# A change to a kernel

A Trainium2 kernel in Tile. Each change is traced through the code before it is run; then its result is given, and at the end why.

## The inputs

From the reference program:

~~~python
kernel_name = 'mk_macaron_d1_jaxref_r8_fdc018'
_drawn_inputs = setup_inputs
def setup_inputs(seed: int=0):
    np.random.seed(seed)
    _w = jnp.asarray
    def _L0_attn_setup():
        import jax, jax.numpy as jnp
        import numpy as np
        D_MODEL = 256
        N_HEADS = 16
        HEAD_DIM = D_MODEL // N_HEADS
        key = jax.random.key(seed)
        ks = jax.random.split(key, 5)
        b, l, d = (2, 256, D_MODEL)
        x = jax.random.normal(ks[0], (b, l, d), dtype=jnp.float32)
        s_qkv = 1.0 / np.sqrt(d)
        W_qkv = jax.random.uniform(ks[1], (3 * d, d), dtype=jnp.float32, minval=-s_qkv, maxval=s_qkv)
        b_qkv = jax.random.uniform(ks[2], (3 * d,), dtype=jnp.float32, minval=-s_qkv, maxval=s_qkv)
        W_out = jax.random.uniform(ks[3], (d, d), dtype=jnp.float32, minval=-s_qkv, maxval=s_qkv)
        b_out = jax.random.uniform(ks[4], (d,), dtype=jnp.float32, minval=-s_qkv, maxval=s_qkv)
        return {'x': x, 'W_qkv': W_qkv, 'b_qkv': b_qkv, 'W_out': W_out, 'b_out': b_out}
    _L0_attn_in = _L0_attn_setup()
    def _L0_ffn_setup():
        import jax, jax.numpy as jnp
        import numpy as np
        HIDDEN = 256
        N_EXPERTS = 8
        N_SHARED = 2
        TOP_K = 2
        MOE_FF = 176
        SHARED_FF = N_SHARED * MOE_FF
        SCALE = 2.5
        BATCH, SEQ = (2, 128)
        key = jax.random.key(seed)
        ks = jax.random.split(key, 8)
        s = 0.02
        return {'hidden_states': jax.random.normal(ks[0], (BATCH, SEQ, HIDDEN), jnp.float32), 'gate_w': jax.random.normal(ks[1], (N_EXPERTS, HIDDEN), jnp.float32) * s, 'shared_wg': jax.random.normal(ks[2], (SHARED_FF, HIDDEN), jnp.float32) * s, 'shared_wu': jax.random.normal(ks[3], (SHARED_FF, HIDDEN), jnp.float32) * s, 'shared_wd': jax.random.normal(ks[4], (HIDDEN, SHARED_FF), jnp.float32) * s, 'exp_wg': jax.random.normal(ks[5], (N_EXPERTS, MOE_FF, HIDDEN), jnp.float32) * s, 'exp_wu': jax.random.normal(ks[6], (N_EXPERTS, MOE_FF, HIDDEN), jnp.float32) * s, 'exp_wd': jax.random.normal(ks[7], (N_EXPERTS, HIDDEN, MOE_FF), jnp.float32) * s}
    _L0_ffn_in = _L0_ffn_setup()
    _d = {'L0_attn_x': _L0_attn_in['x'], 'L0_attn_W_qkv': _L0_attn_in['W_qkv'], 'L0_attn_b_qkv': _L0_attn_in['b_qkv'], 'L0_attn_W_out': _L0_attn_in['W_out'], 'L0_attn_b_out': _L0_attn_in['b_out'], 'L0_ffn_gate_w': _L0_ffn_in['gate_w'], 'L0_ffn_shared_wg': _L0_ffn_in['shared_wg'], 'L0_ffn_shared_wu': _L0_ffn_in['shared_wu'], 'L0_ffn_shared_wd': _L0_ffn_in['shared_wd'], 'L0_ffn_exp_wg': _L0_ffn_in['exp_wg'], 'L0_ffn_exp_wu': _L0_ffn_in['exp_wu'], 'L0_ffn_exp_wd': _L0_ffn_in['exp_wd']}
    _x0 = _d['L0_attn_x']
    _d['L0_attn_x'] = jax.random.normal(jax.random.fold_in(jax.random.key(seed), 1), (4, 1024, 256), dtype=_x0.dtype)
    del _x0
    return _d
def setup_inputs(seed=0):
    import zlib
    import numpy as np
    out = dict(_drawn_inputs(seed))
    spreads = {}
    factors = {'L0_ffn_shared_wg': 2.873,
     'L0_ffn_shared_wu': 2.839,
     'L0_ffn_shared_wd': 2.84,
     'L0_ffn_gate_w': 3.099,
     'L0_ffn_exp_wg': 2.689}
    for name, (base, spread) in spreads.items():
        noise = np.random.default_rng([zlib.crc32(name.encode()), seed]).standard_normal(out[name].shape)
        drawn = base * np.exp(spread * noise) if base else spread * noise
        out[name] = jnp.asarray(drawn.astype(out[name].dtype))
    for name, factor in factors.items():
        out[name] = (out[name] * factor).astype(out[name].dtype)
    return out
~~~

## The kernel

This version passes the check below. Parts that the changes do not touch are left out, as marked.

~~~python
import bisect
from functools import partial
import numpy as np
import concourse.bass as bass
import concourse.tile as tile
from concourse import mybir
from concourse.masks import make_identity
from concourse._compat import with_exitstack
F32 = mybir.dt.float32
F32R = mybir.dt.float32r
BF16 = mybir.dt.bfloat16
F16 = mybir.dt.float16
# ... lines 13 to 19 left out
B, L, D = 4, 1024, 256
T = B * L
NT = T // 128
NX = 8
FF = 176
WBLK = 2432
# ... lines 26 to 28 left out
GROUPS2 = ((0, 16), (16, 16))
# ... lines 30 to 39 left out
POOL_E = "gpsimd"
TURN = 5.0
PUT = 5.8
WEXP = 10.0
# ... lines 44 to 49 left out
AGAIN = 1
# ... lines 51 to 55 left out
AHEAD = 2
# ... lines 57 to 60 left out
LOW = NX * WBLK * 4
ROUTED = 22656
FIXED = True
def bc(ap, shape):
    return ap.to_broadcast(shape)
class Q:
    __slots__ = ("t", "needs", "tags", "eng", "after", "bufs", "mem", "act", "rush")
    def __init__(self, t, needs=(), tags=(), eng="tensor", after=(), bufs=(), mem=(), act=None, rush=0.0):
        self.t, self.needs, self.tags, self.eng, self.after, self.bufs, self.mem = t, needs, tags, eng, after, bufs, mem
        self.act, self.rush = act, rush
class Arena:
# ... lines 72 to 88 left out
    def plan(self, wants):
        blocks, got = list(self.blocks), []
        for key, n, side in wants:
# ... lines 92 to 97 left out
            bisect.insort(blocks, (at, at + n, key))
            got.append((at, at + n, key))
        return blocks, got
class Plan:
    SYNC = 0.07
    def __init__(self):
        self.clock = dict.fromkeys(("tensor", "vector", "scalar", "gpsimd", "sync"), 0.0)
        self.boxes, self.slots, self.done, self.stale, self.home, self.last = {}, [], set(), set(), {}, {}
        self.slot_of = {}
        self.table = None
        self.arena = Arena(ARENA, LOW)
    def box(self, ap):
        name = ap.tensor.name
        home = self.home.get(name)
        dims = ap.ap
        if not isinstance(ap.offset, int):
            return home[0] if home else "wexp", 0, 128, 0, 1 << 40
        step = dims[0][0] if dims[0][0] else 1
        p0, f0 = divmod(ap.offset, step) if dims[0][1] > 1 or step > 1 else (0, ap.offset)
# ... lines 117 to 119 left out
        if home:
            name, f0, f1 = home[0], f0 + home[1], f1 + home[1]
# ... lines 122 to 130 left out
    def touch(self, ap, write, t, eng):
# ... lines 132 to 136 left out
        key = (p0, p1, f0, f1, eng, write)
        bs[key] = max(t, bs.get(key, 0.0))
# ... lines 139 to 142 left out
    def take(self, want, rings):
        self.arena.blocks, ((s, e, _),) = self.arena.plan([want])
        t = max([p[2] for p in self.arena.past if p[0] < e and s < p[1]], default=0.0)
        for r in rings:
            r.base, s = s, s + r.size
            self.boxes[r.key] = {(0, 128, r.base, s, None, True): t}
            self.last[r.key] = t
    def take_part(self, want, ring):
        self.arena.blocks, ((s, e, _),) = self.arena.plan([want])
        t = max([p[2] for p in self.arena.past if p[0] < e and s < p[1]], default=0.0)
        self.boxes.setdefault(ring.key, {})[0, 128, s, e, None, True] = t
        self.last[ring.key] = max(t, self.last.get(ring.key, 0.0))
    def free(self, key, rings):
        i = next(i for i, b in enumerate(self.arena.blocks) if b[2] == key)
        s, e, _ = self.arena.blocks.pop(i)
        self.arena.past.append((s, e, max(self.last[r.key] for r in rings)))
# ... lines 159 to 176 left out
    def start(self, q):
        if any(f not in self.done for f in q.after):
            return None
        if q.mem and self.arena.plan(q.mem) is None:
# ... lines 181 to 184 left out
        for ring in q.bufs:
            if ring.base is not None:
                f0, f1 = ring.span()
                for k, b in self.boxes[ring.key].items():
                    if k[2] < f1 and f0 < k[3]:
                        t = max(t, b + self.SYNC)
        for tag in q.tags:
            free = self.open_slots(tag)
            if not free:
                return None
            t = max(t, min(s[0] for s in free) + self.SYNC)
            if tag != "d":
                room = PSUM_MAX[tag] - sum(s[2] == tag for s in self.slots)
                busy = sorted((s[0] for s in free if s[4] == tag), reverse=True)
# ... lines 199 to 201 left out
    def run(self, streams):
        live = [(g, next(g, None)) for g in streams]
        live = [x for x in live if x[1] is not None]
        while live:
# ... lines 206 to 212 left out
            assert ready, [(g.__name__, q.t, q.after, q.mem) for g, q in live]
# ... lines 214 to 221 left out
class Ordered:
    def __init__(self, tc, plan, name, pin):
        self.tc, self.plan, self.name, self.pin = tc, plan, name, pin
        self.engine, self.last = getattr(tc.nc, name), []
    def cost(self, op, outs, ins, extra):
        def free(a):
# ... lines 228 to 231 left out
        n = max(free(a) for a in outs[:1] + (ins[:1] if self.name != "tensor" else []))
        if self.name == "tensor":
# ... lines 234 to 236 left out
            if dt == F32:
                m = outs[0].ap[0][1]
                first = m > 32 or outs[0].offset // outs[0].ap[0][0] == 0
                return (4 * n / 2400.0 if first else 0.025), 0.126
            if not isinstance(ins[1].offset, int):
# ... lines 242 to 256 left out
    def __getattr__(self, op):
        f = getattr(self.engine, op)
        def call(*a, **k):
            r = f(*a, **k)
            if op == "value_load":
                self.plan.issue(self.name, 0.05, (), a[:1])
            if isinstance(r, bass.BassInstruction):
# ... lines 264 to 266 left out
                if "out" not in k:
                    outs, aps = aps[:1] + outs, aps[1:]
                ins = aps + ins
                off = k.get("in_offset")
                put = k.get("out_offset")
                for o in (off, put):
                    if o is not None:
                        ins.append(o.ap)
                cost, tail = self.cost(op, outs, ins, "bias" in k)
                if op == "activation" and a[2] in (AF.Silu, AF.Exp, AF.Sigmoid) and a[2] != self.plan.table:
                    self.plan.table = a[2]
                    self.plan.clock[self.name] += 1.283
                self.plan.issue(self.name, cost, outs, ins, tail, "dma" in op, put is not None)
                if self.pin:
                    for name in self.last[:1] if put is not None else self.last:
                        self.tc.add_manual_dep(
                            r.ins, name,
                            mybir.DependencyInfo(mybir.DependencyClass.NoSync, mybir.DependencyReason.DATA),
                            reason="order",
                        )
                    self.last = self.last + [r.ins.name] if put is not None else [r.ins.name]
            return r
        return call
class Engines:
    def __init__(self, tc, plan):
        for n in ("tensor", "vector", "scalar", "gpsimd", "sync"):
            setattr(self, n, Ordered(tc, plan, n, n in PIN))
class Ring:
    def __init__(self, net, key, shape, dt, bufs, side="hi"):
        self.net, self.key, self.shape, self.dt, self.bufs, self.side = net, key, shape, dt, bufs, side
        self.words = int(np.prod(shape[1:]))
        self.each = (self.words * mybir.dt.size(dt) + 31) // 32 * 32
        self.base, self.count, self.live, self.made = None, 0, [], {}
    @property
    def size(self):
        return self.each * self.bufs
    def view(self, i):
        i %= self.bufs
        if i not in self.made:
            at = self.base + i * self.each
            t = self.net.hand.alloc_sbuf_tensor_at(f"{self.key}_{i}", list(self.shape), self.dt, offset=self.net.arena + at)
            self.net.plan.home[t.name] = (self.key, at)
            self.made[i] = t.ap()
        return self.made[i]
    def span(self):
        at = self.base + (self.count % self.bufs) * self.each
        return at, at + self.each
    def get(self):
        assert self.base is not None, self.key
        i, self.count = self.count, self.count + 1
        if FIXED:
            return self.view(i)
        t = self.net.trial.tile(self.shape, self.dt, name=f"{self.key}_{i}")
        self.net.plan.home[t.tensor.name] = (self.key, self.base + (i % self.bufs) * self.each)
        self.live.append(t.tensor.name)
        if len(self.live) > self.bufs:
            self.net.plan.stale.add(self.live.pop(0))
        return t
    def free(self):
        self.net.plan.stale.update(self.live)
        self.base = None
class Net:
    def __init__(self, ctx, tc, ins, out):
        self.tc = tc
        self.plan = Plan()
        self.nc = Engines(tc, self.plan)
        self.ins, self.out = ins, out
        self.const = ctx.enter_context(tc.tile_pool(name="const", bufs=1))
        self.ps = ctx.enter_context(tc.tile_pool(name="ps", bufs=1, space=PSUM))
        self.dram = ctx.enter_context(tc.tile_pool(name="scratch", bufs=1, space=DRAM))
        self.banks = {}
        for i in range(SHARED + 1):
            p = self.ps.tile([128, 512], F32, name=f"bank{i}")
            slot = [0.0, p, None, i == SHARED, None]
            self.plan.slots.append(slot)
            self.plan.slot_of[p.tensor.name] = slot
        if FIXED:
            self.hand, self.arena = tc.nc, (tc.nc.sbuf_usable_end - ARENA) // 32 * 32
        else:
            self.trial = ctx.enter_context(tc.tile_pool(name="trial", bufs=1))
        self.constants()
    def psum(self, tag):
        slot = min(self.plan.open_slots(tag), key=lambda s: s[0])
        slot[2] = slot[4] = tag
        return slot[1]
    def drop(self, *ps):
        for p in ps:
            self.plan.slot_of[p.tensor.name][2] = None
    def constants(self):
# ... lines 356 to 361 left out
        nc.gpsimd.affine_select(
            out=self.lower, in_=self.ones, pattern=[[1, 128]], compare_op=ALU.is_gt,
            fill=0.0, base=0, channel_multiplier=-1,
# ... lines 365 to 367 left out
        nc.gpsimd.affine_select(
            out=self.cmask[:, 384:512], in_=self.cmask[:, 384:512], pattern=[[-1, 128]],
            compare_op=ALU.is_ge, fill=-1e30, base=0, channel_multiplier=1,
        )
        it = cp.tile([128, 128], I32, name="it")
        nc.gpsimd.iota(it, pattern=[[1, 128]], base=0, channel_multiplier=0)
# ... lines 374 to 378 left out
        nc.gpsimd.iota(ii, pattern=[[128, 2 * NT]], base=0, channel_multiplier=1)
# ... lines 380 to 383 left out
        self.before = cp.tile([128, NX, NX], F32, name="before")
        nc.vector.memset(self.before, 128.0)
        nc.gpsimd.affine_select(
            out=self.before, in_=self.before, pattern=[[1, NX], [-1, NX]], compare_op=ALU.is_gt,
            fill=0.0, base=0, channel_multiplier=0,
# ... lines 389 to 393 left out
class Phase:
    SETS = {}
    def __init__(self, net, key):
        self.net, self.key, self.nc, self.plan, self.ins = net, key, net.nc, net.plan, net.ins
# ... lines 398 to 400 left out
        for group in self.SETS.values():
            for name, spec in group.items():
                self.rings[name] = Ring(net, f"{key}.{name}", *spec)
    def f(self, *a):
        return (self.key,) + a
    def flag(self, *a):
        self.plan.done.add(self.f(*a))
# ... lines 408 to 411 left out
    def g_memory(self, group, t, after=()):
        rings = [self.rings[n] for n in self.SETS[group]]
        want = self.key + group, sum(r.size for r in rings), rings[0].side
        yield Q(t, eng="sync", after=after, mem=(want,))
        self.plan.take(want, rings)
        self.flag("mem", group)
    def free(self, group):
        rings = [self.rings[n] for n in self.SETS[group]]
        self.plan.free(self.key + group, rings)
        for r in rings:
            r.free()
        self.flag("free", group)
    def split(self, hi, lo, src, eng="vector"):
        self.nc.scalar.copy(hi, src)
        getattr(self.nc, eng).tensor_tensor(lo, src, hi.bitcast(F32), ALU.subtract)
# ... lines 427 to 433 left out
    def g_weight(self, t, key, pair, raw, width, count, flag, after=(), scale=None):
        nc = self.nc
        for i in range(count):
            yield Q(t + 0.5 * i, eng="sync", after=after, bufs=self.rg(raw))
            if i == 0:
                hi, lo = (self.sb(p) for p in pair)
            r = self.sb(raw)
            c = slice(i * width, (i + 1) * width)
            nc.sync.dma_start(r[:, 0:width], self.ins[key][:, c])
# ... lines 443 to 445 left out
            self.split(hi[:, c], lo[:, c], r[:, 0:width])
        self.w[flag] = (hi, lo)
        self.flag("w", flag)
    def turned(self, n, xns, w, gate):
        nc = self.nc
        hi = lo = None
        for k in range(2):
# ... lines 453 to 457 left out
            if k == 0:
                hi, lo = self.sb("xth"), self.sb("xtl")
            nc.scalar.copy(hi[:, k, :], p)
            nc.vector.tensor_tensor(lo[:, k, :], p, hi[:, k, :].bitcast(F32), ALU.subtract)
            self.drop(p)
        self.xt[n] = (hi, lo)
# ... lines 464 to 509 left out
def feed_sets(groups, sides, many, again, ahead):
# ... lines 511 to 513 left out
    return last | {
        "dense": dict(
# ... lines 516 to 522 left out
        "wexp": dict(wexp=([128, NX * WBLK], F32R, 1, "lo")),
        "wraw": dict(raw=([128, 608], F32, 2, sides[3])),
# ... lines 525 to 536 left out
            xg=([128, 256], F32, XG, sides[0]), gh=([128, 256], F32R, 3, sides[0]), gl=([128, 256], F32R, 3, sides[0]), rs_=([128, FF], F32, 2, sides[0]),
            hb=([128, 192], F32, 3, sides[0]), ah=([128, 128], F32R, BACK, sides[0]), al=([128, 128], F32R, BACK, sides[0]), rr=([128, 128], F32R, BACK, sides[0]),
            yo=([128, 256], F32, 3, sides[0]),
        ),
        "comb": dict(
            slot=([128, nj], I32, 2, sides[1]), goal=([128, nj], I32, 2, sides[1]), texp=([1, nj], I32, 2, sides[1]),
            wt0=([128, nt], F32, 2, sides[1]), wt1=([128, nt], F32, 2, sides[1]),
            cx=([128, many, 256], F32, ahead, sides[1]), cy=([128, many, 512], F32, 2 if again else 3, sides[1]),
        ),
    }
class FeedForward(Phase):
    def __init__(self, net, key, src, dst, base, ready, mem, late, groups, sides, many, again=0, ahead=3):
        self.SETS, self.groups, self.again, self.ahead = feed_sets(groups, sides, many, again, ahead), groups, again, ahead
        super().__init__(net, key)
        self.src, self.dst, self.base, self.many = src, dst, base, many
        self.xt, self.gu, self.hs, self.rt, self.r, self.seq, self.w, self.late = {}, {}, {}, {}, {}, [], {}, {}
        self.mid = net.dram.tile([T, D], F32, name=f"{key}mid")
        for gi, (t0, nt) in enumerate(groups):
            nj = 2 * nt + NX - 1
            self.rt[gi] = dict(
                gi=gi, t0=t0, nt=nt, nj=nj,
                xnd=net.dram.tile([nt * 128, D], F32, name=f"{key}xnd{gi}"),
                ysd=net.dram.tile([(2 * nt + nj) * 128, D], F32, name=f"{key}ysd{gi}"), puts=[],
            )
        self.chunks = list(range(0, NT, 4))
        start = self.early(len(self.chunks))
        F = self.f
        def when(n):
            after = (F("mem", "dx"),) + ready(4 * n + 3) if n < len(self.chunks) else (F("fetch", len(self.seq) - 1 - HOLDOFF[n - len(self.chunks)]),)
            return self.chunk_at(n) - EARLY, after, ((F("gu", n - 2, 2),) if n > 1 else ())
        def store(t):
            r = next(r for r in self.rt.values() if r["t0"] <= t < r["t0"] + r["nt"])
            return r["xnd"][(t - r["t0"]) * 128:(t - r["t0"] + 1) * 128, :]
        dense = (F("mem", "dense"),)
        self.streams = [
            self.g_memory("dense", base - 20, mem),
            self.g_memory("dx", base - 20, mem + dense),
            self.g_memory("dwr", base - 20, mem + ((F("mem", "dx"),) if sides[2] != "hi" else (F("mem", "route"),))),
            self.g_weights(base),
            self.g_memory("wraw", base - 18, mem + (F("mem", "dwr"),)),
            self.g_memory("routed", base - 18, mem + ((F("mem", "route"), F("free", "wraw"), F("free", "dwr")) if sides[2] != "hi" else ())),
# ... lines 578 to 584 stand in the diff
            self.streams.append(self.g_memory("fin", base, mem + (F("free", "wexp"),)))
        for gi, (t0, nt) in enumerate(groups):
            r = self.rt[gi]
            r["at"] = self.early((t0 + nt) // 4)
            r["start"] = max(start, r["at"] + 10)
            start = r["start"] + TILE * r["nj"]
            r["end"] = start
            self.seq += [(r, j) for j in range(r["nj"])]
            self.streams += [self.g_route(gi), self.g_combine(gi)]
    def early(self, n):
        whole = len(self.chunks) - self.again
        return self.base + CHUNK * min(n, whole) + 3.0 * max(0, n - whole)
    def chunk_at(self, n):
        if n < len(self.chunks):
            return self.early(n)
        return self.rt[len(self.groups) - 1]["end"] - LATE + CHUNK * (n - len(self.chunks))
    def passes(self):
        n = len(self.chunks)
        for i, t0 in enumerate(self.chunks):
            yield i, t0, int(i >= n - self.again)
        for i in range(n, n + self.again):
            yield i, self.chunks[i - self.again], 2
    def g_weights(self, base):
        dense = (self.f("mem", "dwr"),)
        yield from self.g_weight(base - 14.1, "sgu", ("sgh", "sgl"), "wr", 768, 2, "sg", dense)
        yield from self.g_weight(base - 4, "sdn", ("sdh", "sdl"), "wr", 768, 1, "sd", dense)
        self.free("dwr")
    def g_experts(self, t0, dt, after):
        nc = self.nc
        ring, each = self.rings["wexp"], WBLK * 4
        ring.base, self.wf = 0, None
        parts = [(e, a) for e in range(NX) for a in (0, 608)]
        held = []
        for n, (e, a) in enumerate(parts + [(NX, 0)]):
            if n < len(parts):
                if a == 0:
                    want = f"{ring.key}{e}", each, e * each
                    yield Q(t0 + dt * n - 4, eng="sync", after=after, mem=(want,))
                    self.plan.take_part(want, ring)
                    if e == NX - 1:
                        self.flag("mem", "wexp")
# ... lines 626 to 639 stand in the diff
        for n, t0, part in self.passes():
            if part == 1:
                yield Q(self.chunk_at(n), tags=("a",), after=(self.f("n", n), self.f("w", "sg")))
                hi, lo = self.xt[n]
                p = self.psum("a")
                ops = []
                for k in range(2):
                    c = slice(k * 768 + 352, k * 768 + 360)
                    wh, wl = (w[:, c] for w in self.w["sg"])
                    ops += [(wh, hi[:, k, :]), (wh, lo[:, k, :]), (wl, hi[:, k, :])]
                self.mm3(p[0:8, :], ops)
                self.gu[n, 2, 0] = p
                self.flag("gu", n, 2)
                continue
            for m in range(3):
                for s in range(2):
                    after = (self.f("n", n), self.f("w", "sg")) + ((self.f("y", len(self.seq) - 1 - KEEP),) if part == 2 else ())
                    yield Q(self.chunk_at(n) + 2.6 * m + 1.3 * s, tags=("a",), after=after)
                    hi, lo = self.xt[n]
                    p = self.psum("a")
                    ops = []
                    for k in range(2):
                        c = slice(k * 768 + (3 * s + m) * 128, k * 768 + (3 * s + m + 1) * 128)
                        wh, wl = (w[:, c] for w in self.w["sg"])
                        ops += [(wh, hi[:, k, :]), (wh, lo[:, k, :]), (wl, hi[:, k, :])]
                    self.mm3(p, ops)
                    self.gu[n, m, s] = p
                self.flag("gu", n, m)
    def g_glu(self):
        nc = self.nc
        for n, t0, part in self.passes():
            for m in (2,) if part == 1 else range(3):
                at = self.chunk_at(n) + 2.6 * m + 2.6 if part != 1 else self.chunk_at(n) + 1.5
                scores = m == 2 and part != 2
                yield Q(at, eng="scalar", after=(self.f("gu", n, m),), act=AF.Silu if part != 1 else None,
                        bufs=self.rg(*((["s"] if part != 1 else []) + (["lg"] if scores else []))))
                g = self.gu.pop((n, m, 0))
                if scores:
                    lg = self.sb("lg")
                    nc.scalar.copy(lg, g[0:8, :] if part == 1 else g[96:104, :])
                if part == 1:
                    self.drop(g)
                else:
                    u = self.gu.pop((n, m, 1))
                    s = self.sb("s")
                    nc.scalar.activation(s, g, AF.Silu)
                    self.drop(g)
                    yield Q(at + 0.5, needs=(s, u), eng="vector")
                    nc.vector.tensor_tensor(s, s, u, ALU.mult)
                    self.drop(u)
                    full = n - 1 if part == 0 else n - 1 - self.again * (n == len(self.chunks))
                    yield Q(at + 1.0, needs=(s,), eng="scalar", after=(self.f("down", full),) if n and (m or self.rings["hh"].bufs < 4) else (), bufs=self.rg("hh", "hl"))
                    a, b = self.sb("hh"), self.sb("hl")
                    nc.scalar.copy(a, s)
                    (nc.gpsimd if m in POOL_H else nc.vector).tensor_tensor(b, s, a.bitcast(F32), ALU.subtract)
                    self.hs[n, m] = (a, b)
                    self.flag("h", n, m)
                if scores:
                    yield from self.scores(t0, lg, at)
# ... lines 699 to 714 left out
    def g_down(self):
        nc = self.nc
        ahead, many = [], self.many
        todo = [(n, t0, i) for n, t0, part in self.passes() if part != 1 for i in range(4)]
        late = len(self.chunks)
        def load(n, t0, i):
            t = t0 + i
            yield Q(self.chunk_at(n) + 8.5 + i, eng="sync", after=(self.f("n", n),), bufs=self.rg("xr") if n < late or t % many == 0 else ())
            if n < late or t % many == 0:
                self.xr = self.sb("xr")
            x = self.xr[:, 0 if n < late else t % many, :]
# ... lines 726 to 728 left out
        for k, (n, t0, i) in enumerate(todo):
# ... lines 730 to 746 left out
            ring, x = ahead.pop(0)
# ... lines 748 to 750 left out
            if n < late:
                yield Q(at + 1.4, needs=(x,), eng="sync")
                nc.sync.dma_start(self.mid[(t0 + i) * 128:(t0 + i + 1) * 128, :], x)
            elif (t0 + i) % many == many - 1:
                self.late[t0 + i + 1 - many] = ring
                self.flag("late", t0 + i + 1 - many)
            if more and i == 3:
                yield from load(*todo[k + 1])
        yield Q(at, eng="sync", after=(self.f("scores", len(self.groups) - 1),) + ((self.f("x", "done", len(self.groups) - 1),) if self.again else ()))
        self.free("dense")
        self.free("dx")
    def g_route(self, gi):
        nc, net = self.nc, self.net
        R = partial(Q, rush=NEAR)
        r = self.rt[gi]
        nt, nj, at = r["nt"], r["nj"], r["at"] - RUSH
# ... lines 767 to 773 left out
        yield R(at, eng="scalar", after=(self.f("logits", gi), self.f("mem", "route")) + ((self.f("routed", gi - 1),) if gi else ()))
# ... lines 775 to 797 left out
        yield R(at, needs=(oh,), eng=V)
        nc.vector.memset(both[:, nt, :], 0.0)
        nc.vector.tensor_tensor(both[:, 0:nt, :], oh[:, 0], oh[:, 1], ALU.add)
        yield R(at, needs=(both,), tags=("m",))
# ... lines 802 to 809 left out
        yield R(at, needs=(pc,), eng=V)
        nc.vector.tensor_tensor(cmp_, bc(pc[:, n8:n8 + NX, None], S4), bc(net.steps[:, None, 0:nt + 1], S4), ALU.is_gt)
        yield R(at, needs=(cmp_,), eng=V)
        nc.vector.tensor_reduce(tiles, cmp_, AX.X, ALU.add)
        prod, start, ends = sm("prod", NX, NX), sm("start", NX), sm("ends", NX)
        yield R(at, needs=(tiles,), eng=V)
        nc.vector.tensor_tensor(prod, net.before, bc(tiles[:, None, :], [128, NX, NX]), ALU.mult)
        yield R(at, needs=(prod,), eng=V)
        nc.vector.tensor_reduce(start, prod, AX.X, ALU.add)
        pos = sc
        yield R(at, needs=(start,), eng=V)
# ... lines 821 to 825 left out
        yield R(at, needs=(sc,), eng=V)
        nc.vector.tensor_tensor(t2, bc(pos[:, None, :, :], [128, 2, nt, NX]), oh, ALU.mult)
        yield R(at, needs=(tmp,), eng=V)
        nc.vector.tensor_reduce(posf, t2, AX.X, ALU.add)
        yield R(at, needs=(posf,), eng=V)
# ... lines 831 to 834 left out
        yield R(at, needs=(posi,), eng=V)
        nc.vector.tensor_scalar(hii, posi, 7, None, ALU.arith_shift_right)
        yield R(at, needs=(hii,), eng=V)
        nc.vector.tensor_copy(hif, hii)
        yield R(at, needs=(hif,), eng=V)
        nc.vector.scalar_tensor_tensor(lof, hif, -128.0, posf, ALU.mult, ALU.add)
        pv = None
        for k in range(2):
            for a in range(0, nt, 4):
# ... lines 844 to 847 left out
                raw = oi[:, :, k]
                if k + a == 0:
                    nc.gpsimd.memset(oi[:, :, 2], 0.0)
                nc.vector.tensor_tensor(raw, bc(net.iota_h[:, None, 0:nj], S5), bc(hif[:, k, c, None], S5), ALU.is_equal)
                nc.vector.tensor_tensor(oi[:, :, 1 - k], raw, bc(val[:, c, None], S5), ALU.mult)
# ... lines 853 to 862 left out
        yield R(at, needs=(pv,), eng=V)
# ... lines 864 to 868 left out
        yield R(at, needs=(inv,), eng=V)
# ... lines 870 to 872 left out
        yield R(at, needs=(inv,), eng=V)
        nc.vector.tensor_tensor(full, inv[:, 0], inv[:, 2], ALU.add)
        yield R(at, needs=(full, spare), eng=V)
        nc.vector.scalar_tensor_tensor(spare, full, 1.0, spare, ALU.subtract, ALU.mult)
        nc.vector.scalar_tensor_tensor(full, inv[:, 1], 2.0, inv[:, 2], ALU.mult, ALU.add)
        yield R(at, needs=(full, spare), eng=V)
        nc.vector.scalar_tensor_tensor(goal[:, 0:nj], spare, 2.0 * mid, full, ALU.add, ALU.add)
        te = sm("te", nj, NX)
        yield R(at, eng=V)
        nc.vector.tensor_tensor(te, bc(net.iota[0:1, 0:nj, None], [1, nj, NX]), bc(ends[0:1, None, :], [1, nj, NX]), ALU.is_ge)
        tj = sm("tj", nj)
        yield R(at, eng=V, needs=(te,))
        nc.vector.tensor_reduce(tj, te, AX.X, ALU.add)
        yield R(at, eng=V, needs=(tj,))
        nc.vector.tensor_scalar(tj, tj, float(NX - 1), float(WBLK), ALU.min, ALU.mult)
        texp = self.sb("texp")
        yield R(at, eng=V, needs=(tj,))
# ... lines 890 to 908 left out
        if gi == len(self.groups) - 1:
            self.free("route")
    def g_fetch(self):
        nc = self.nc
        for n, (r, j) in enumerate(self.seq):
            after = (self.f("slot", r["gi"]), self.f("mem", "routed")) + ((self.f("turn", n - XG),) if n >= XG else ())
# ... lines 915 to 922 left out
    def g_routed(self):
        nc, n = self.nc, len(self.seq)
        f = self.f
        for i in range(-2, n + BACK):
            r, j = self.seq[min(max(i, 0), n - 1)]
            at = r["start"] + TILE * (j + min(i, 0) + max(0, i - n + 1))
            if 0 <= i < n:
                yield Q(at, after=(f("g", i), f("texp", r["gi"]), f("wexp")))
                hi, lo = self.r.pop((i, "g"))
                yield Q(at, tags=("a",), needs=(lo,))
                ev = nc.tensor.value_load(r["texp"][0:1, j:j + 1], min_val=0, max_val=(NX - 1) * WBLK)
                gu = self.psum("a")
                ops = []
                for k in range(2):
                    c = slice(k * 128, (k + 1) * 128)
                    wh = self.wf[:, bass.ds(ev + (GH + k * 352), 352)]
                    wl = self.wf[:, bass.ds(ev + (GL + k * 352), 352)]
                    ops += self.cross(hi[:, c], lo[:, c], wh, wl)
                self.mm3(gu[:, 0:352], ops)
                self.r[i, "u"] = (gu, ev)
                self.flag("u", i)
            m = i - BACK
            if 0 <= m:
                yield Q(at + 0.9, after=(f("b", m),))
                wf = self.wf
                ah, al, rr, ev = self.r.pop((m, "o"))
                yield Q(at + 0.9, tags=("d",), needs=(al, rr))
                y = self.psum("d")
                self.mm3(y[:, 0:256], self.cross(ah, al, wf[:, bass.ds(ev + AH, 256)], wf[:, bass.ds(ev + AL, 256)])
                         + [(rr, wf[:, bass.ds(ev + RH, 256)]), (rr[0:64, :], wf[0:64, bass.ds(ev + RL, 256)])])
# ... lines 953 to 963 left out
            if 0 <= i - 1 < n:
                yield Q(at + 1.6, after=(f("hr", i - 1),))
                h, ev = self.r.pop((i - 1, "h"))
# ... lines 967 to 970 left out
                self.r[i - 1, "q"] = (p, ev)
                self.flag("o", i - 1)
        ring = self.rings["wexp"]
        for e in range(NX):
            self.plan.free(f"{ring.key}{e}", [ring])
        ring.free()
        self.flag("free", "wexp")
    def g_turn(self):
        nc = self.nc
        for n, (r, j) in enumerate(self.seq):
# ... lines 981 to 983 left out
            hi, lo = self.sb("gh"), self.sb("gl")
            yield Q(at - 2.0, eng="scalar", needs=(p,))
            nc.scalar.copy(hi, p[:, 0:256])
            nc.vector.tensor_tensor(lo, p[:, 0:256], hi.bitcast(F32), ALU.subtract)
            self.drop(p)
            self.r[n, "g"] = (hi, lo)
            self.flag("g", n)
    def g_act(self):
        nc, hb = self.nc, []
        for n, (r, j) in enumerate(self.seq):
            at = r["start"] + TILE * j
            yield Q(at + 0.9, eng="scalar", after=(self.f("u", n),), bufs=self.rg("rs_"))
            gu, ev = self.r.pop((n, "u"))
# ... lines 997 to 1006 left out
            self.r[n, "h"] = (h, ev)
            self.flag("hr", n)
    def g_back(self):
        nc = self.nc
        for n, (r, j) in enumerate(self.seq):
            at = r["start"] + TILE * j
            yield Q(at + 3.7, eng="scalar", after=(self.f("o", n),) + ((self.f("y", n - BACK),) if n >= BACK else ()), bufs=self.rg("ah", "al", "rr"))
            p, ev = self.r.pop((n, "q"))
# ... lines 1015 to 1021 left out
            self.r[n, "o"] = (ah, al, rr, ev)
            self.flag("b", n)
    def g_out(self):
        nc = self.nc
        for n, (r, j) in enumerate(self.seq):
# ... lines 1027 to 1038 left out
            group = f"{self.key}put{r['gi']}"
# ... lines 1040 to 1045 left out
        self.free("routed")
    def g_combine(self, gi):
# ... lines 1048 to 1050 left out
        before = ((self.f("x", "done", gi - 1),) if gi else ()) + (self.f("routed", gi),)
        final = gi == len(self.groups) - 1
        kept = NT - 4 * self.again
        ring, ready = ("fy", (self.f("mem", "fin"),)) if final and self.again else ("cy", ())
        def load(t):
# ... lines 1056 to 1060 left out
            held = "cx" if len(xs) < self.ahead or ring == "cy" else "fx"
# ... lines 1062 to 1068 left out
        for i, t in enumerate(steps):
            while len(ys) < min(len(steps), i + (2 if ring == "cy" else len(steps))):
                k = len(ys)
                yield Q(xs[0][0] - 3 + 2.0 * k, eng="sync", after=before + ready + (self.f("ys", gi),), bufs=self.rg(ring))
                y = self.sb(ring)
# ... lines 1074 to 1081 left out
            while ring == "fy" and len(xs) < len(steps):
# ... lines 1083 to 1088 left out
        if final:
            self.free("comb")
    def add(self, r, t, x, y, at, rows):
        nc = self.nc
        if x is None:
            yield Q(at + 5, eng="vector", after=(self.f("late", r["t0"] + t),))
            x = self.late.pop(r["t0"] + t)
# ... lines 1096 to 1103 left out
class Attention(Phase):
    SETS = {
# ... lines 1106 to 1121 left out
        "va1": dict(va1=([128, 8, VW], F32, 1, "lo")),
        "max": dict(junk=([128, 512], BF16, 2), m1=([128, 16], F32, 4), m2=([128, 16], F32, 4), mb=([128, 3, 16], BF16, 2),
                    m3=([128, 48], F32, 2), mr=([48, 128], BF16, 2)),
        "pt": dict(pt=([128, 4, 512], F32, 3, "lo"), ev=([128, 512], F32, 2, "lo")),
# ... lines 1126 to 1128 left out
    def __init__(self, net, key, src, dst, base, ready, mem, late):
        super().__init__(net, key)
        self.src, self.dst, self.base = src, dst, base
        self.xt, self.w, self.va, self.ot, self.st, self.rows, self.ev = {}, {}, {}, {}, {}, {}, {}
        self.sq, self.sk = {}, {}
        F = self.f
        def when(n):
            b, c = divmod(n, 2)
            return self.at(4 * b + NORM_AT + 0.5 * c), (F("mem", "ln"),) + ready(8 * b + 4 * c + 3), ((F("xfree", b - 1),) if b else ())
# ... lines 1138 to 1140 left out
        last = mem
        for i, g in enumerate(order):
            self.streams.append(self.g_memory(g, t - 10 + 0.1 * i, last))
            last = (F("mem", g),)
        for i, g in enumerate(["slot1", "slot2", "va0", "pt", "va1", "out"]):
            self.streams.append(self.g_memory(g, t - 9 + 0.1 * i, last + late))
            last = (F("mem", g),)
# ... lines 1148 to 1150 left out
        wr = (F("mem", "wr"),)
# ... lines 1152 to 1159 left out
    def at(self, u):
        return self.base + UNIT * u
    def g_bias(self, t):
        nc = self.nc
        yield Q(t, eng="sync", after=(self.f("mem", "wr"),))
# ... lines 1165 to 1170 left out
        yield Q(t + 4, eng="sync", after=(self.f("w", "wv"), self.f("mem", "wo")))
# ... lines 1172 to 1179 left out
        raw = self.sb("wr")
        hi, lo = self.sb("woh"), self.sb("wol")
        nc.sync.dma_start(raw, self.ins["wo"])
        yield Q(t + 7, eng="vector", needs=(raw,))
        self.split(hi, lo, raw)
        self.w["wo"] = (hi, lo)
        yield Q(t + 9, tags=("m",), needs=(bvb, raw))
        p = self.psum("m")
        for k in range(2):
            nc.tensor.matmul(p[:, 0:256], lhsT=bvb[:, k * 128:(k + 1) * 128], rhs=raw[:, k * 256:(k + 1) * 256], start=(k == 0), stop=(k == 1))
# ... lines 1190 to 1192 left out
        self.free("wr")
        self.flag("w", "wo")
    def g_slots(self):
        nc = self.nc
        for i in range(NSTK):
            yield Q(self.at(i - 2.2), eng="gpsimd", after=(self.f("mem", f"slot{i}"),))
# ... lines 1199 to 1203 left out
    def g_qk(self):
        nc = self.nc
        for b in range(B):
            st = None
            for j in range(4):
                for c in range(2):
                    at = self.at(4 * b + QK_AT) + QK_STEP * (2 * j + c) - (0 if b else HEAD)
                    after = (self.f("n", 2 * b + c), self.f("w", "wq"), self.f("bqk"), self.f("mem", "qk"))
                    yield Q(at, tags=("m",), after=after + ((self.f("stacked", 4 * b - 1),) if b else ()))
                    if st is None:
                        st = self.st[b] = [self.sb(f"st{i}") for i in range(3)]
                    hi, lo = self.xt[2 * b + c]
                    p = self.psum("m")
                    ops = []
                    for k in range(2):
                        w = slice(k * 512 + j * 128, k * 512 + (j + 1) * 128)
                        wh, wl = (x[:, w] for x in self.w["wq"])
                        ops += [(wh, hi[:, k, :]), (wh, lo[:, k, :]), (wl, hi[:, k, :])]
# ... lines 1222 to 1233 left out
    def g_stack(self):
        nc = self.nc
        for u in range(16):
# ... lines 1237 to 1245 left out
            self.flag("stacked", u)
        self.free("qk")
    def g_v(self):
        nc = self.nc
        for b in range(B):
            for t in range(8):
                at = self.at(4 * b + V_AT) + V_STEP * t
                after = (self.f("n", 2 * b + t // 4), self.f("w", "wv"), self.f("mem", f"va{b % 2}")) + ((self.f("values", b - 2),) if b > 1 else ())
# ... lines 1254 to 1257 left out
                hi, lo = self.xt[2 * b + t // 4]
# ... lines 1259 to 1261 left out
                for k in range(2):
                    wh, wl = (w[:, k * 256:(k + 1) * 256] for w in self.w["wv"])
                    ops += self.cross(hi[:, k, c], lo[:, k, c], wh, wl)
# ... lines 1265 to 1272 left out
        self.free("w")
        self.free("ln")
    def g_max(self):
        nc = self.nc
        total = sum(65 + 133 * (q + 1) + (65 if q > 3 else 0) for q in range(8)) * 4.0
        for u in range(16):
            k = 0.0
            for c in range(2):
                m = None
                for qi in range(4 * c, 4 * c + 4):
                    parts = [qi + 1] if qi < 4 else [4, qi - 3]
                    for h in range(4):
                        for pi, pn in enumerate(parts):
                            at = self.at(u - LEAD + k / total) - (0 if u else HEAD)
                            needs = () if u % NSTK not in self.sq else (self.sq[u % NSTK][0:96], self.sk[u % NSTK][0:96])
                            yield Q(at, needs=needs, tags=("b",), after=(self.f("stacked", u), self.f("mem", "max")) + ((self.f("max", u - 2, c),) if u > 1 else ()))
# ... lines 1289 to 1307 left out
    def g_rows(self):
# ... lines 1309 to 1339 left out
        self.free("max")
    def g_attend(self):
# ... lines 1342 to 1345 left out
        for (u, c, kb), w in list(zip(seq, cost)) + [((16, 0, 0), 512)]:
            t = self.at(acc / per)
            d = UNIT * w / per
            if u < 16:
                pt = None
                for h0 in (0, 2):
                    needs = () if u % NSTK not in self.sq else (self.sq[u % NSTK][:, c], self.sk[u % NSTK][:, kb // 4])
                    yield Q(t + 0.18 * h0 * d, needs=needs, tags=("a",), after=(self.f("max", u, c), self.f("mem", "pt")), act=AF.Exp)
                    if pt is None:
                        pt = self.sb("pt")
                    self.probs(u, c, kb, pt, h0)
                    yield Q(t + (0.18 * h0 + 0.1) * d, tags=("a",), act=AF.Exp)
                    self.probs(u, c, kb, pt, h0 + 1)
            if (c, kb) == (1, 7):
                self.flag("probs", u)
                if u > 12:
                    self.free(f"slot{u % NSTK}")
            if prev is not None:
# ... lines 1364 to 1366 left out
                if last:
                    if prev[0] % 4 == 3 and prev[1]:
                        self.flag("values", prev[0] // 4)
                        if prev[0] > 8:
                            self.free(f"va{prev[0] // 4 % 2}")
                    after = (self.f("tail", prev[0] - 1, prev[1]),) if prev[0] else ()
                    yield Q(t + VALUES_AT * d + 0.3, needs=(self.av,), eng="scalar", after=after, bufs=self.rg("ev"))
                    ev = self.sb("ev")
                    self.nc.scalar.copy(ev, self.av)
                    self.drop(self.av)
                    self.ev[prev[0], prev[1]] = (ev, t + 0.6 * d)
                    self.flag("ev", prev[0], prev[1])
            if u < 16:
                prev = (u, c, kb, pt)
            acc += w
    def probs(self, u, c, kb, pt, h):
# ... lines 1383 to 1388 left out
        nc.scalar.activation(pt[:, h, 0:n], s[:, 0:n], AF.Exp)
        self.drop(s)
        if kb >= 4 * c and h % 2:
            nc.gpsimd.affine_select(out=pt[:, h - 1:h + 1, 0:128], in_=pt[:, h - 1:h + 1, 0:128], pattern=[[0, 2], [1, 128]],
                                    compare_op=ALU.is_ge, fill=0.0, base=0, channel_multiplier=-1)
    def values(self, u, c, kb, pt):
# ... lines 1395 to 1399 left out
        for h in range(4):
            col = ((u % 4) * 4 + h) * 17
            nc.tensor.matmul(self.av[32 * h:32 * h + 32, 512 - n:512], lhsT=self.va[b][:, kb, col:col + 32],
                             rhs=pt[:, h, 0:n], start=(kb == 0), stop=(kb == nk - 1), skip_group_check=True)
    def g_tail(self):
        nc = self.nc
        for u in range(16):
            b = u // 4
            for c in range(2):
                yield Q(self.at(u + TAIL_AT), after=(self.f("ev", u, c), self.f("mem", "out")))
                ev, at = self.ev.pop((u, c))
                yield Q(at + TAIL_AT * UNIT + 1, needs=(ev,), tags=("m",))
                p = self.psum("m")
                for i in range(4):
                    nc.tensor.transpose(p[:, i * 128:(i + 1) * 128], ev[:, i * 128:(i + 1) * 128], self.ident)
                self.flag("tail", u, c)
                if (u, c) == (15, 1):
                    self.free("pt")
# ... lines 1418 to 1430 left out
    def g_project(self):
# ... lines 1432 to 1438 left out
        for i in range(NT):
# ... lines 1440 to 1445 left out
            x = ahead.pop(i)
            yield Q(at, needs=(x,), tags=("m",), after=(self.f("attn", b, t // 4), self.f("w", "wo")))
            ot = self.ot[b, t // 4]
            nc.gpsimd.tensor_tensor(x, x, self.bo, ALU.add)
            p = self.psum("m")
            for k in range(2):
                nc.tensor.transpose(p[:, k * 128:(k + 1) * 128], ot[:, t % 4, k * 128:(k + 1) * 128], self.ident)
            if t % 4 == 3:
                self.flag("proj", b, t // 4)
            yield Q(at + 0.5, needs=(p,), eng="scalar", bufs=self.rg("oh", "ol"))
            hi, lo = self.sb("oh"), self.sb("ol")
            nc.scalar.copy(hi, p[:, 0:256])
            nc.vector.tensor_tensor(lo, p[:, 0:256], hi.bitcast(F32), ALU.subtract)
            self.drop(p)
            yield Q(at + 1.2, needs=(lo,), tags=("m",))
            y = self.psum("m")
            ops = []
            wh, wl = self.w["wo"]
            for k in range(2):
                c, w = slice(k * 128, (k + 1) * 128), slice(k * 256, (k + 1) * 256)
                ops += self.cross(hi[:, c], lo[:, c], wh[:, w], wl[:, w])
            self.mm3(y[:, 0:256], ops)
            yield Q(at + 1.8, needs=(y,), eng="vector")
            nc.vector.tensor_tensor(x, x, y[:, 0:256], ALU.add)
            self.drop(y)
            yield Q(at + 2.3, needs=(x,), eng="sync")
            nc.sync.dma_start(self.dst[i * 128:(i + 1) * 128, :], x)
            self.flag("x", i)
        self.free("out")
        self.free("wo")
TA = 290.0
TF = 15.5
@with_exitstack
def macaron(ctx, tc, ins, out, stages=3):
    net = Net(ctx, tc, ins, out)
    x1 = net.dram.tile([T, D], F32, name="x1") if stages > 1 else out
    f1 = FeedForward(net, "f", ins["x"], x1, 20.0, lambda t: (), (), (), GROUPS1, (LOW, LOW + ROUTED, "hi", "hi"), 1)
    streams = f1.streams
    if stages > 1:
        x2 = net.dram.tile([T, D], F32, name="x2") if stages > 2 else out
# ... lines 1486 to 1492 stand in the diff
    f = {k: np.ascontiguousarray(v) for k, v in i.items()}
    ca = np.ascontiguousarray
    def kmaj(w):
        return w.reshape(w.shape[0] // 128, 128, w.shape[1]).transpose(1, 0, 2)
    a = {"x": f["L0_attn_x"].reshape(T, D)}
    wg, wu, wd = f["L0_ffn_shared_wg"], f["L0_ffn_shared_wu"], f["L0_ffn_shared_wd"]
    z24 = np.zeros((24, D), np.float32)
    z8 = np.zeros((8, D), np.float32)
    sgu = np.concatenate([wg, f["L0_ffn_gate_w"], z24, wu, z8, z24], 0)
    a["sgu"] = ca(kmaj(sgu.T).reshape(128, 1536))
    sdn = np.concatenate([wd.T, np.zeros((32, D), np.float32)], 0)
    a["sdn"] = ca(kmaj(sdn).reshape(128, 768))
    W, bias = f["L0_attn_W_qkv"], f["L0_attn_b_qkv"]
    order = []
    for j in range(4):
        for u in range(4):
            for qk in range(2):
                h = 4 * u + j
                order += list(range(qk * 256 + h * 16, qk * 256 + h * 16 + 16))
    order = np.array(order)
    a["wqk"] = ca(kmaj(W[order].T).reshape(128, 1024))
    a["bqk"] = ca(bias[order].reshape(4, 128).T)
    a["wv"] = ca(kmaj(W[512:].T).reshape(128, 512))
    a["bvt"] = ca(bias[512:].reshape(2, 128).T)
    a["wo"] = ca(kmaj(f["L0_attn_W_out"].T).reshape(128, 512))
    a["bo"] = f["L0_attn_b_out"].reshape(1, 256)
    eg, eu, ed = f["L0_ffn_exp_wg"], f["L0_ffn_exp_wu"], f["L0_ffn_exp_wd"]
    gu = np.concatenate([eg, eu], 1).transpose(0, 2, 1).reshape(NX, 2, 128, 352).transpose(2, 0, 1, 3).reshape(128, NX, 704)
    dn = ed.transpose(2, 0, 1)
    da = dn[0:128]
    z16 = np.zeros((16, NX, 256), np.float32)
    dr = np.concatenate([dn[128:], z16, dn[128:], z16], 0)
    a["wexp"] = ca(np.concatenate([gu, da, dr], 2))
    return a
def kernel(**inputs):
    import concourse.bacc as _bacc
    from concourse.bass_utils import run_bass_kernel_spmd as _run
    nc = _bacc.Bacc("TRN2", target_bir_lowering=False, num_devices=1)
    arrays = layout(inputs)
    ins = {k: nc.dram_tensor(f"in_{k}", v.shape, mybir.dt.from_np(v.dtype), kind="ExternalInput").ap()
# ... lines 1533 to 1538 left out
~~~

## The check

Each version is built for the chip and then run in the instruction-level simulator with its race detector on. The run must end, and the outputs must be finite and agree with the reference within bounds. A version can fail by a data race, a semaphore race, a deadlock, NaN or inf, wrong values, a read of memory that it has not written, or a refusal by the build. The simulator fills memory that was never written with NaN and refuses most reads of bytes that still belong to an earlier tile. Tile gives a tile its slot at its first write; tiles of one tag take their slots in the order in which the code first writes them, while other ready work may be reordered; a deadlock over slots is found when the kernel is built.

## Change 1, to the kernel above

~~~diff
--- before.py
+++ after.py
@@ -578,7 +578,7 @@
             self.g_memory("comb", base - 19, mem + dense + ((F("w", "sd"),) if sides[2] != "hi" else ())),
             self.g_memory("route", base - 19, mem + (F("mem", "comb"),)),
             self.g_norm(src, self.chunks, when, store, again),
-            self.g_gateup(), self.g_glu(), self.g_down(), self.g_experts(base + WEXP, 4.0, mem + dense),
+            self.g_gateup(), self.g_glu(), self.g_down(), self.g_experts(base + WEXP, 4.0, mem + dense + late),
             self.g_fetch(), self.g_routed(), self.g_turn(), self.g_act(), self.g_back(), self.g_out(),
         ]
         if again:
@@ -626,14 +626,14 @@
                 yield Q(t0 + dt * n - 4, eng="sync", after=(self.f("mem", "wraw"),), bufs=self.rg("raw"))
                 if self.wf is None:
                     self.wf = self.sb("wexp")
-                    w = self.wf.rearrange("p (e f) -> p e f", e=NX)
+                    w = [self.wf[:, i * WBLK:(i + 1) * WBLK] for i in range(NX)]
                 raw = self.sb("raw")
                 nc.sync.dma_start(raw, self.ins["wexp"][:, e, a:a + 608])
                 held.append((e, a, raw))
             if n:
                 e, a, raw = held.pop(0)
                 yield Q(t0 + dt * (n - 1), needs=(raw,), eng="vector")
-                self.split(w[:, e, a:a + 608], w[:, e, 1216 + a:1824 + a], raw, POOL_E)
+                self.split(w[e][:, a:a + 608], w[e][:, 1216 + a:1824 + a], raw, POOL_E)
         self.free("wraw")
         self.flag("wexp")
     def g_gateup(self):
@@ -1486,7 +1486,7 @@
         att = Attention(net, "a", x1, x2, TA, lambda t: (f1.f("x", t),), (f1.f("free", "dense"),), (f1.f("y", len(f1.seq) - 1),))
         streams = streams + att.streams
     if stages > 2:
-        f2 = FeedForward(net, "g", x2, out, att.at(TF), lambda t: (att.f("x", t),), (att.f("stacked", 15),), (att.f("ev", 15, 1),), GROUPS2, (LOW, "hi", 34816, LOW + ROUTED), 2, AGAIN, AHEAD)
+        f2 = FeedForward(net, "g", x2, out, att.at(TF), lambda t: (att.f("x", t),), (att.f("stacked", 15),), (att.f("free", "pt"), att.f("free", "va1")), GROUPS2, (LOW, "hi", 34816, LOW + ROUTED), 2, AGAIN, AHEAD)
         streams = streams + f2.streams
     net.plan.run(streams)
 def layout(i):
~~~

### Trace

1. Hunks in order.
 - Hunk 1: the third argument of `g_experts` becomes `mem + dense + late`. It touches only planner flags, read at the eight `mem=(want,)` yields.
 - Hunk 2: `w` turns from a rearranged view into a list of eight column slices of `self.wf`; the `split` operands become `w[e][:, a:a + 608]` and `w[e][:, 1216 + a:1824 + a]`.
 - Hunk 3: `late` of `f2` changes from `att.f("ev", 15, 1)` to `att.f("free", "pt"), att.f("free", "va1")`.
 - No shape, PSUM tag, pool or engine changes.

2. Is `late` in scope and a tuple? `__init__` takes `late` after `mem`. Its printed body sets `self.late` to a dict but never rebinds the local `late`. For f1 the positional arguments are `(), (), GROUPS1`, so `late` is `()` and its gates stay the same. For f2 it is a tuple of two flag tuples. Before the edit, the printed constructor did not use `late` at all, so dropping `ev 15 1` removes no wait.

3. Are both flags ever set under those names? `att.f("free", "pt")` is `("a", "free", "pt")`. `Phase.free(group)` ends in `self.flag("free", group)`, which adds that same tuple. `pt` is freed in `g_tail` under `if (u, c) == (15, 1)`. For the va blocks, `prev[0] % 4 == 3 and prev[1]` holds at u = 3, 7, 11, 15. The test `prev[0] > 8` leaves 11 and 15. At 11, 11 // 4 % 2 = 0 frees `va0`; at 15, 15 // 4 % 2 = 1 frees `va1`. The last trip is reached because of the sentinel `((16, 0, 0), 512)`. Both flags appear once.

4. Could the planner run out of ready streams, tripping `assert ready`? The new edge runs from attention's tail to f2's experts. `g_tail` needs `ev` and `mem out`; `g_attend` needs `max`, `mem pt` and PSUM. No printed attention gate names a flag of f2, so the edge adds no cycle of flags.

5. Arena placement could also close a cycle. Expert e wants fixed bytes e * 9728, so the eight end at 77824 = `LOW`. f2's `sides[2]` is 34816, inside expert 3 (29184 to 38912). A `dwr` placed there must come and go before expert 3. Its wanted time is `base - 20` against `base + WEXP + 24 - 4` for expert 3. The added gate only holds the experts back, so `dwr` cannot lose its place because of it. `dwr` waits on `mem dx`, its weights on `mem dwr`, and `g_weights` frees it; none waits on experts.

6. A delayed expert also frees `wraw` later, and `routed` waits on `free wraw`. `wraw` itself waits on `mem dwr` only, so the chain remains linear. A "hi" block (`comb`, `route`) falling below 77824 while the experts wait would be harmful. The placement loop and `ARENA` are left out, so that cannot be settled; both blocks are wanted at `base - 19`, well before the experts at `base + 6`, in the old version as well.

7. Do the slices address the same bytes? Old: `p (e f)` with f = 2432, index e, columns a. New: columns e * 2432 + a. For e = 0, a = 0: hi 0 to 608, lo 1216 to 1824. For e = 3, a = 608: hi starts at 7296 + 608 = 7904, lo at 7296 + 1824 = 9120, ending 9728 = 4 * 2432. For e = 7, a = 608: lo ends at 17024 + 2432 = 19456, the tensor's width. Identical.

8. Is `w` bound before use? It is created at n = 0 under `if self.wf is None`; the first `split` comes at n = 1. The last trip, n = 16, pops (7, 608), so w[7] exists. `split` calls `hi.bitcast(F32)` on a unit-step two-dimensional slice, as legal as the former operand. Scalar copies, gpsimd subtracts, all SBUF; the Trainium skill's bar on GpSimd reaching PSUM is not touched.

9. Does the first expert write still follow the attention readers? `take_part` runs only when the arena has the range free, and the new gate puts it after the frees of `pt` and `va1`. The trace order thus only becomes stricter. Readers in `g_routed` still wait on `f("wexp")`, set after the loop ends.

10. Weighing: no operand, byte or arithmetic changes, and the extra gates are always satisfied. The riskiest access is the first expert split into low arena bytes formerly owned by attention; `self.free("pt")` and the `va1` free precede it, closing it. A small doubt stays with the unprinted placement code. The forecast is a pass.

Verdict before the run: it passes the check (chance of passing: 88 in 100).

### Result

The version passed the check.

## Why change 1 passed

A near version read memory that it had not written, or went out of bounds:

~~~text
RuntimeError: Attempt to read data for sbuf tensor f.wexp_0_132 (id: 29) accessed memory that's potentially conflicting with
  - f.wexp_at0_133 (line 312, id: 30)
~~~

From that version to this one:

~~~diff
--- before.py
+++ after.py
@@ -309,8 +309,4 @@
             self.made[i] = t.ap()
         return self.made[i]
-    def part(self, at, words):
-        t = self.net.hand.alloc_sbuf_tensor_at(f"{self.key}_at{at}", [128, words], self.dt, offset=self.net.arena + at)
-        self.net.plan.home[t.name] = (self.key, at)
-        return t.ap()
     def span(self):
         at = self.base + (self.count % self.bufs) * self.each
@@ -583,5 +579,5 @@
             self.g_memory("route", base - 19, mem + (F("mem", "comb"),)),
             self.g_norm(src, self.chunks, when, store, again),
-            self.g_gateup(), self.g_glu(), self.g_down(), self.g_experts(base + WEXP, 4.0, mem + dense),
+            self.g_gateup(), self.g_glu(), self.g_down(), self.g_experts(base + WEXP, 4.0, mem + dense + late),
             self.g_fetch(), self.g_routed(), self.g_turn(), self.g_act(), self.g_back(), self.g_out(),
         ]
@@ -632,6 +628,4 @@
                     self.wf = self.sb("wexp")
                     w = [self.wf[:, i * WBLK:(i + 1) * WBLK] for i in range(NX)]
-                    if FIXED:
-                        w[:NX - 1] = [ring.part(i * each, WBLK) for i in range(NX - 1)]
                 raw = self.sb("raw")
                 nc.sync.dma_start(raw, self.ins["wexp"][:, e, a:a + 608])
@@ -1493,5 +1487,5 @@
         streams = streams + att.streams
     if stages > 2:
-        f2 = FeedForward(net, "g", x2, out, att.at(TF), lambda t: (att.f("x", t),), (att.f("stacked", 15),), (att.f("ev", 15, 1),), GROUPS2, (LOW, "hi", 34816, LOW + ROUTED), 2, AGAIN, AHEAD)
+        f2 = FeedForward(net, "g", x2, out, att.at(TF), lambda t: (att.f("x", t),), (att.f("stacked", 15),), (att.f("free", "pt"), att.f("free", "va1")), GROUPS2, (LOW, "hi", 34816, LOW + ROUTED), 2, AGAIN, AHEAD)
         streams = streams + f2.streams
     net.plan.run(streams)
~~~

The change could most easily have broken in how the expert slots are written and later read. `g_routed` reads `self.wf[:, bass.ds(ev + ..., 352)]` at an offset held in a register, so its reads can reach any expert of the one tensor made by `self.wf = self.sb("wexp")`. The version stays right because `w = [self.wf[:, i * WBLK:(i + 1) * WBLK] for i in range(NX)]` takes its pieces from that same tensor: writer and reader carry one name, and expert 7 ends at column 19456, the tensor's width.

The near version replaced the first seven pieces by `ring.part(i * each, WBLK)`, a second `alloc_sbuf_tensor_at` over the same bytes under the name `..._at{at}`. Its message names exactly such a pair: a read of `f.wexp_0_132` conflicting with `f.wexp_at0_133`, the piece for expert 0. The rule behind the message: the simulator refuses most reads, through one tensor, of bytes last written through another. The reading instruction is not named; likely a `g_routed` matmul.

The stricter gates, `late` and the frees of `pt` and `va1`, only delay the experts; both flags are set once in the printed code. The near version already had the same slice list, but overrode seven of its eight pieces.

On a chip. No chip run of this version is shown, and a pass in the simulator leaves that open.

The trace in hindsight. The forecast was right. Step 7 decided it by recounting the slices as columns of the one tensor, and step 3 by finding both flags set. Steps 7 and 8 did not say that keeping a single tensor name is what matters. Step 10 holds for f2's first expert split, the one that can write bytes formerly owned by attention; f1's `late` is `()`, so the frees do not gate its experts. Step 6 is false in "`wraw` itself waits on `mem dwr` only": its gate is `mem + (F("mem", "dwr"),)`, and f2's `mem` holds `att.f("stacked", 15)`; neither waits on the experts, so the conclusion stands. Steps 5 and 6 rested on the left-out placement code and left a doubt about `comb` and `route`; the pass settles it for this schedule in the simulator.

To carry over. When a buffer's writes are re-sliced, check that the pieces are views of the tensor that the register-offset reads use, not second allocations over its bytes; for each added gate, find the line that sets its flag.
